# A change to a kernel

A Trainium2 kernel in raw Bass. Each change is traced through the code before it is run; then its result is given, and at the end why.

## The inputs

From the reference program:

~~~python
kernel_name = 'mk_xattn_ffn_d1_seqx_r4_8832a4'
~~~

The reference program's inputs, by name, type and shape:

~~~text
x: float32 [16, 128, 256]
ctx_1024: float32 [16, 128, 256]
L0_xattn_w_q: float32 [256, 256]
L0_xattn_b_q: float32 [256]
L0_xattn_w_k: float32 [256, 256]
L0_xattn_b_k: float32 [256]
L0_xattn_w_v: float32 [256, 256]
L0_xattn_b_v: float32 [256]
L0_xattn_w_o: float32 [256, 256]
L0_xattn_b_o: float32 [256]
L0_ffn_W_fc: float32 [1024, 256]
L0_ffn_W_proj: float32 [256, 1024]
~~~

## The kernel

This version passes the check below. Parts that the changes do not touch are left out, as marked.

~~~python
import concourse.bass as bass
import numpy as np
from concourse import mybir
from contextlib import ExitStack
def layout():
    batches, seq, model, heads, ffn = 16, 128, 256, 16, 1024
    return batches, seq, model, heads, model // heads, ffn
def spikes_of(y, steps, beta, threshold):
    beta, threshold = np.float32(beta), np.float32(threshold)
    mem, count = np.float32(0.0), 0
    for _ in range(steps):
        reset = np.float32(mem > threshold)
        mem = beta * mem + y - reset * threshold
        count += int(mem > threshold)
    return count
def spike_levels(steps, beta, threshold):
    levels = []
    for j in range(steps):
        below = int(np.float32(0.0).view(np.int32))
        above = int(np.float32(steps * threshold).view(np.int32))
        while above - below > 1:
            middle = (below + above) // 2
            if spikes_of(np.int32(middle).view(np.float32), steps, beta, threshold) > j:
                above = middle
            else:
                below = middle
        levels.append(float(np.int32(below).view(np.float32)))
    return levels
def xattn_ffn_program(nc, x, ctx_t, wq_t, wk_t, wv_t, wo_t, wfc_t, wproj_t, qk_bias, b_v, b_o, out):
    F32, F32R = mybir.dt.float32, mybir.dt.float32r
    BF16, F16, I32 = mybir.dt.bfloat16, mybir.dt.float16, mybir.dt.int32
    ALU = mybir.AluOpType
    ACT = mybir.ActivationFunctionType
    AX = mybir.AxisListType
    B, S, D, H, DH, F = layout()
    P = 128
    GB = 2
    G = B // GB
    GT = GB * S
    C = D // P
    FC = F // P
    FI = FC // 2
    HQ = 4
    NQ = H // HQ
    GQ = GB * NQ
    PARTS = 3
    KINDS = 2
    PART_ROWS = [[0, 0, 0, 1, 1, 2], [0, 1, 2, 0, 1, 0]]
    BLOCKS = len(PART_ROWS[0])
    ROWS = BLOCKS * DH
    ROWS_M = ROWS + PARTS
    QKB = 3
    VB = 3
    PB = 3
    HBUF = 4
    VW = PARTS * DH + 1
    HB = H // 2
    STEPS, BETA, THRESHOLD = 5, 0.9, 1.0
    LEVELS = spike_levels(STEPS, BETA, THRESHOLD)
    EPS = 1e-5
    WARM_UP, WARM, WARM_ROWS = 56, 8, 32
    SCALE = DH ** -0.5
    T_S1, T_MAX, T_MSPLIT, T_MT = -8, -7, -4, -3
    T_ST, T_PLO, T_PV, T_OEV, T_OT, T_OP = 0, 1, 2, 6, 7, 8
    T_NORM1, T_CTX, T_XT = -22, -17, -20
    T_QK = [-13, -14]
    T_V, T_XB = -10, 3
    T_DEV2, T_NORM2, T_XT2 = 13, 14, 16
    T_G = [18, 20, 22, 24]
    T_H = [21, 23, 25, 27]
    T_Y, T_LIF, T_FIN = 27, [29, 30, 31, 32, 33], 34
    LEAD_NORM, LEAD_XT, LEAD_V = [0, -5, -4], [0, -5, -3], [0, 2]
    LEAD_XB = [-3, -3] + [1] * (G - 2)
    LEAD_QK, LEAD_V_C = [[0, 0, 2, 2], [0, 1]], [-2, 2]
    T_STATS1, T_DEV1, T_WV, T_WO = [-17, -5, -1, 4, 12, 20, 28], [-15, -4, 0, 7, 15, 23, 31], -15, -2
    STATS1_LOAD = [1, 2, 2, 3, 3, 3, 3]
    T_FC, T_PROJ = 0, 1
    PLO_DVE = (0, 2)
    def plo_on_dve(i):
        return i % NQ in PLO_DVE
    FILL = T_G[0] - T_S1 - 2
    FILL_GROUPS, T_AHEAD = 4, -6
    QUARTERS = range(min(T_NORM1, T_CTX), (G - 1) * GQ + T_FIN + 1)
    def at(u, start, step, count):
        i, rest = divmod(u - start, step)
        return i if rest == 0 and 0 <= i < count else None
    def group_at(u, start):
        return at(u, start, GQ, G)
    def lead_at(u, start, lead):
        for g in range(G):
            if u == start + GQ * g - (lead[g] if g < len(lead) else 0):
                return g
        return None
    def batch_at(u, start):
        return at(u, start, NQ, B)
    def quarter_at(u, start):
        return at(u, start, 1, B * NQ)
    ctx = ExitStack()
    with ctx:
        def sb(name, shape, dt):
            return ctx.enter_context(nc.sbuf_tensor(name, shape, dt))
        def pb(name, shape, dt):
            return ctx.enter_context(nc.psum_tensor(name, shape, dt))
        def sem(name):
            return ctx.enter_context(nc.semaphore(name))
        X = sb("X", [P, B, D], F32)
        xn = sb("xn", [P, GB, D], F32)
        xn2 = sb("xn2", [P, GB, D], F32)
        xt_hi = sb("xt_hi", [P, C, GT], F32R)
        xt_lo = sb("xt_lo", [P, C, GT], F32R)
        ctx_raw = sb("ctx_raw", [P, C, GT], F32)
        ctx_hi = sb("ctx_hi", [P, C, GT], F32R)
        ctx_lo = sb("ctx_lo", [P, C, GT], F32R)
        qk_rest = sb("qk_rest", [P, KINDS, C, GT], F32)
        parts = sb("parts", [P, KINDS, PARTS, C, GT], BF16)
        H8 = H // C
        K_first = sb("K_first", [P, C, GT], F32)
        Q_first = sb("Q_first", [P, H8, C, GT], F32)
        Q = sb("Q", [P, QKB, H, GT], BF16)
        K = sb("K", [P, QKB, H, GT], BF16)
        V = sb("V", [P, VB, GB, H, VW], BF16)
        v_rest = sb("v_rest", [P, GB, D], F32)
        row_max = sb("row_max", [P, 3, H], F32)
        m_rest = sb("m_rest", [P, H], F32)
        m_parts = sb("m_parts", [P, PARTS, H], BF16)
        m_rows = sb("m_rows", [PARTS * H, 2, S], BF16)
        prob = sb("prob", [P, PB, HQ * S], F32)
        prob_hi, prob_lo = prob[:, :, :].bitcast(BF16)[:, :, 1::2], prob[:, :, :].bitcast(F16)[:, :, 0::2]
        inv_sum = sb("inv_sum", [P, H], F32)
        att = sb("att", [P, D], F32)
        att_hi = sb("att_hi", [P, C, S], F32R)
        att_lo = sb("att_lo", [P, C, S], F32R)
        x2_hi = sb("x2_hi", [P, C, GT], F32R)
        x2_lo = sb("x2_lo", [P, C, GT], F32R)
        h_act = sb("h_act", [P, HBUF, 2, GT], F32)
        y_in = sb("y_in", [P, GB, D], F32)
        spikes = sb("spikes", [P, GB, D], F32)
        w_sizes = [("k", C, D), ("q", C, D), ("v", C, D), ("o", C, D), ("fc", C, F), ("proj", FC, D)]
        q_space = Q[:, QKB - 1, :, :].rearrange("p h t -> p (h t)").bitcast(F32)
        W_raw = {n: q_space[:, C * D * i:C * D * (i + 1)].rearrange("p (c w) -> p c w", c=C)
                 for i, (n, c, w) in enumerate(w_sizes[0:4])}
        W_raw.update({n: sb(f"w_{n}_raw", [P, c, w], F32)[:, :, :] for n, c, w in w_sizes[4:]})
        W_hi = {n: sb(f"w_{n}_hi", [P, c, w], F32R) for n, c, w in w_sizes[0:5]}
        W_lo = {n: sb(f"w_{n}_lo", [P, c, w], F32R) for n, c, w in w_sizes[0:5]}
        WS = 512
        W_SLICES = C * F // WS
        bias_qk = sb("bias_qk", [P, 2 * C], F32)
        of_head = sb("of_head", [P, H8], F32)
        bias_v = sb("bias_v", [P, C], F32)
        bias_v_wide = sb("bias_v_wide", [P, C, P], F32)
        bias_o = sb("bias_o", [P, D], F32)
        ident = sb("ident", [P, P], F32)
        ident_bf = sb("ident_bf", [P, P], BF16)
        stats = sb("stats", [P, 2, B, 6], F32)
        mean_var = sb("mean_var", [P, 2, B, 2], F32)
        var_eps = sb("var_eps", [P, 2, B], F32)
        exponent = sb("exponent", [P, B], F32)
        rstd = sb("rstd", [P, 2, B], F32)
        shift = sb("shift", [P, 2, B], F32)
        p_s = pb("p_s", [P, HQ, S], F32)
        p_st = pb("p_st", [P, HQ * S], F32)
        p_o = pb("p_o", [P, 2, 512], F32)
# ... lines 163 to 171 left out
        def p_qk(kind, g, m):
            if kind == 0 and g < FILL_GROUPS:
                return p_y[:, m, :]
            return p_mm[:, GT * m:GT * (m + 1)]
        def y_bank(g, k):
            return p_mm[:, 0:D] if g == G - 1 and k else p_y[:, k, :]
        def scores(i):
            if i < FILL and i % 2:
                return p_g[:, :, :].rearrange("p j (h s) -> p (j h) s", s=S)
            return p_s[:, :, :]
        def scores_read(i):
            return i if i > FILL else i - 1
        x_in = [sem(f"x_in_{i}") for i in range(4)]
        ctx_in, w_in = sem("ctx_in"), {n: sem(f"w_in_{n}") for n, _, _ in w_sizes}
# ... lines 186 to 204 left out
        st_done, exp_done, plo_done, plo_pool_done, pv_done = (
            sem(n) for n in ("st_done", "exp_done", "plo_done", "plo_pool_done", "pv_done"))
        inv_done = sem("inv_done")
# ... lines 208 to 214 left out
        def w_slice(w, n, s):
            whole = w[n] if w is W_raw else w[n][:, :, :]
            return whole.rearrange("p c w -> p (c w)")[:, WS * s:WS * (s + 1)]
        block = ctx.enter_context(nc.Block())
        @block.sync
        def _(sp):
            def load_w(n, w):
                sp.dma_start(W_raw[n], w.rearrange("(c p) w -> p c w", p=P)).then_inc(w_in[n], 16)
            def load_x(b0, b1, done):
                sp.dma_start(X[:, b0:b1, :], x[b0:b1, :, :].rearrange("b s d -> s b d")).then_inc(done, 16)
            def load_ctx(g):
                if g:
                    sp.wait_ge(ctx_hi_done, g)
                    sp.wait_ge(ctx_lo_done, g)
                sp.dma_start(ctx_raw[:, :, :], ctx_t[:, GT * g:GT * (g + 1)].rearrange("(c p) t -> p c t", p=P))\
                    .then_inc(ctx_in, 16)
# ... lines 231 to 246 left out
            for u in QUARTERS:
                n = batch_at(u, T_MT)
                if n:
                    sp.wait_ge(mcopy_done, n + 1)
# ... lines 251 to 253 left out
                for kind in range(KINDS):
                    g = lead_at(u, T_QK[kind] + 2, LEAD_QK[kind])
                    if g:
                        if g == QKB - 1:
# ... lines 258 to 261 left out
                        if g >= QKB:
                            sp.wait_ge(st_done, GQ * (g - QKB + 1))
                        for part, ready in enumerate((qk_a[kind], qk_b[kind], qk_c[kind])):
                            sp.wait_ge(ready, C * g if part == 0 else g)
                            for r, p in enumerate(PART_ROWS[kind]):
                                if p == part:
                                    dst = (Q, K)[kind][r:ROWS:BLOCKS, g % QKB, :, :]
                                    sp.dma_start(dst.rearrange("d (h m) t -> d h (m t)", m=C),
                                                 parts[:, kind, part, :, :].rearrange("p m t -> p (m t)"))\
                                        .then_inc(stacked[kind], 16)
                g = group_at(u, T_CTX + 2)
                if g and g + 1 < G:
                    load_ctx(g + 1)
                if u == T_QK[0] + 2:
                    load_w("o", wo_t)
                    load_w("fc", wfc_t)
                if u == T_PROJ:
                    load_w("proj", wproj_t)
                g = group_at(u, T_FIN)
                if g is not None:
                    if g < G - 1:
                        sp.wait_ge(fin_done, g + 1)
                        sp.dma_start(out[GB * g:GB * (g + 1), :, :].rearrange("b s d -> s b d"),
                                     X[:, GB * g:GB * (g + 1), :]).then_inc(out_done, 16)
                    else:
                        for k in range(GB):
                            sp.wait_ge(fin_done, g + k + 1)
# ... lines 289 to 291 left out
        def _(pool):
            msplit_steps = [0]
            def msplit_tick(ins):
                msplit_steps[0] += 1
                ins.then_inc(msplit_step, 1)
                pool.wait_ge(msplit_step, msplit_steps[0])
            rstd_steps = [0]
            def rstd_tick(ins):
                rstd_steps[0] += 1
                ins.then_inc(rstd_step, 1)
                pool.wait_ge(rstd_step, rstd_steps[0])
            def deviation(k, b0, b1, done):
                v, y, t = (a[:, k, b0:b1] for a in (var_eps, rstd, shift))
                rstd_tick(nc.gpsimd.tensor_scalar(v, mean_var[:, k, b0:b1, 1], EPS, None, ALU.add))
                rstd_tick(nc.gpsimd.tensor_tensor(y, v, exponent[:, 0:b1 - b0], ALU.pow))
                rstd_tick(nc.gpsimd.tensor_tensor(t, mean_var[:, k, b0:b1, 0], y, ALU.mult))
                nc.gpsimd.tensor_scalar(t, t, -1.0, None, ALU.mult).then_inc(done, 1)
            def ones_of_k():
                pool.wait_ge(v_ones_done, 1)
                rows = K[ROWS:ROWS_M, 0, :, :].rearrange("p h t -> p (h t)").bitcast(F32)
                two_ones = float(np.array([0x3f803f80], np.uint32).view(np.float32)[0])
                nc.gpsimd.memset(rows, two_ones).then_inc(k_ones_done, 1)
                pool.wait_ge(k_ones_done, 1)
# ... lines 315 to 324 left out
            for u in QUARTERS:
                i = quarter_at(u, T_PLO)
                if i is not None and not plo_on_dve(i):
                    pool.wait_ge(exp_done, i + 1)
                    nc.gpsimd.tensor_tensor(prob_lo[:, i % PB, :], prob[:, i % PB, :], prob_hi[:, i % PB, :],
                                            ALU.subtract).then_inc(plo_pool_done, 1)
                n = batch_at(u, T_MSPLIT)
                if n is not None:
                    pool.wait_ge(max_done, NQ * (n + 1))
                    if n:
                        pool.wait_ge(mt_done, n)
# ... lines 336 to 340 left out
                    nc.gpsimd.tensor_tensor(m_parts[:, 2, :], m_rest[:, :], m_parts[:, 1, :],
                                            ALU.subtract).then_inc(msplit_done, 1)
                g = group_at(u, T_CTX + 1)
                if g is not None and g != 1:
                    pool.wait_ge(ctx_hi_done, g + 1)
                    if g:
                        pool.wait_ge(v_done, g)
                    nc.gpsimd.tensor_tensor(ctx_lo[:, :, :], ctx_raw[:, :, :], ctx_hi[:, :, :].bitcast(F32),
                                            ALU.subtract).then_inc(ctx_lo_done, 1)
                g = lead_at(u, T_V + 3, LEAD_V_C)
                if g is not None:
                    pool.wait_ge(v_b, g + 1)
# ... lines 353 to 355 left out
                    nc.gpsimd.tensor_tensor(V[:, g % VB, :, :, 2 * DH:3 * DH], rest,
                                            V[:, g % VB, :, :, DH:2 * DH], ALU.subtract).then_inc(v_c, 1)
                g = lead_at(u, T_XB, LEAD_XB)
                if g is not None:
                    if g == 0:
# ... lines 361 to 365 left out
                for kind in range(KINDS):
                    g = lead_at(u, T_QK[kind] + 2, LEAD_QK[kind])
                    if g:
                        pool.wait_ge(qk_b[kind], g)
                        nc.gpsimd.tensor_tensor(parts[:, kind, 2, :, :], qk_rest[:, kind, :, :],
                                                parts[:, kind, 1, :, :], ALU.subtract).then_inc(qk_c[kind], 1)
                for g in range(1, G):
                    if u == T_DEV1[g - 1]:
                        pool.wait_ge(aggr1_done, GB * (g + 1))
                        deviation(0, GB * g, GB * (g + 1), dev1_done)
                g = group_at(u, T_DEV2)
                if g is not None:
                    pool.wait_ge(aggr2_done, GB * (g + 1))
                    deviation(1, GB * g, GB * (g + 1), dev2_done)
        @block.scalar
        def _(act):
            def copy(dst, src):
                return nc.scalar.activation(dst, src, ACT.Copy)
            def split_hi(n, s):
                act.wait_ge(w_in[n], 16)
                copy(w_slice(W_hi, n, s), w_slice(W_raw, n, s)).then_inc(w_hi_done[n], 1)
            def normalise(dst, k, b, done):
                nc.scalar.activation(dst, X[:, b, :], ACT.Identity, bias=shift[:, k, b:b + 1],
                                     scale=rstd[:, k, b:b + 1]).then_inc(done, 1)
# ... lines 390 to 392 left out
            for u in QUARTERS:
                i = quarter_at(u, T_ST)
                if i is not None:
                    act.wait_ge(st_done, i + 1)
# ... lines 397 to 399 left out
                for j in range(FI):
                    g = group_at(u, T_G[j] + 1)
                    if g is not None:
                        i = FI * g + j
                        act.wait_ge(relu_done, i + 1)
                        nc.scalar.activation(h_act[:, i % HBUF, :, :], h_act[:, i % HBUF, :, :],
                                             ACT.Square).then_inc(sq_done, 1)
                g = group_at(u, T_Y)
                if g is not None and g < G - 1:
                    act.wait_ge(h_done, FI * (g + 1))
                    if g:
                        act.wait_ge(count_done, STEPS * g)
                    copy(y_in[:, :, :], p_y[:, :, :]).then_inc(y_done, 1)
                for kind in range(KINDS):
                    g = lead_at(u, T_QK[kind] + 1, LEAD_QK[kind])
                    if g:
                        act.wait_ge(qk_r[kind], C * g)
                        copy(parts[:, kind, 1, :, :], qk_rest[:, kind, :, :]).then_inc(qk_b[kind], 1)
                g = lead_at(u, T_V + 2, LEAD_V)
                if g is not None:
                    act.wait_ge(v_r, g + 1)
                    copy(V[:, g % VB, :, :, DH:2 * DH], v_rest[:, :, :].rearrange("p k (h d) -> p k h d", h=H))\
                        .then_inc(v_b, 1)
                n = batch_at(u, T_OT)
                if n is not None:
                    act.wait_ge(ot_done, n + 1)
# ... lines 426 to 428 left out
                for j in range(FI):
                    g = group_at(u, T_G[j])
                    if g is not None:
                        i = FI * g + j
# ... lines 433 to 435 left out
                        nc.scalar.activation(h_act[:, i % HBUF, :, :], p_g[:, :, :], ACT.Relu).then_inc(relu_done, 1)
                g = group_at(u, T_CTX)
                if g:
                    act.wait_ge(ctx_in, 16 * (g + 1))
                    act.wait_ge(v_done, g)
                    copy(ctx_hi[:, :, :], ctx_raw[:, :, :]).then_inc(ctx_hi_done, 1)
                for kind in range(KINDS):
                    g = lead_at(u, T_QK[kind], LEAD_QK[kind])
                    if g is not None:
                        act.wait_ge(qk_done[kind], g + 1)
# ... lines 446 to 454 left out
                        for m in range(C):
                            nc.scalar.activation(parts[:, kind, 0, m, :], p_qk(kind, g, m), ACT.Identity,
                                                 bias=bias_qk[:, C * kind + m:C * kind + m + 1]).then_inc(qk_a[kind], 1)
                g = lead_at(u, T_V, LEAD_V)
                if g is not None:
                    act.wait_ge(v_done, g + 1)
                    if g >= VB:
                        act.wait_ge(pv_done, GQ * (g - VB + 1))
                    copy(V[:, g % VB, :, :, 0:DH], p_v).then_inc(v_a, 1)
                g = group_at(u, T_XT2)
                if g is not None:
                    act.wait_ge(xt2_done, g + 1)
                    if g:
                        act.wait_ge(g_done, FI * g)
                    copy(x2_hi[:, :, :], p_t[:, :].rearrange("p (c t) -> p c t", c=C)).then_inc(xt2_hi, 1)
                g = lead_at(u, T_XT, LEAD_XT)
                if g is not None:
                    act.wait_ge(xt_done, g + 1)
                    if g:
                        act.wait_ge(qk_done[0], g)
                    copy(xt_hi[:, :, :], p_t[:, :].rearrange("p (c t) -> p c t", c=C)).then_inc(xt_hi_done, 1)
                n = batch_at(u, T_MT)
                if n is not None:
                    act.wait_ge(mt_done, n + 1)
# ... lines 479 to 481 left out
                    if n == 0:
                        act.wait_ge(mcopy_done, n + 1)
                        act.dma_start(Q[ROWS:ROWS_M, 0, :, S * n:S * (n + 1)], m_rows[:, n % 2, :]).then_inc(mrow_in, 16)
                g = lead_at(u, T_NORM1, LEAD_NORM)
                if g is not None:
                    act.wait_ge(dev1_done, g + 1)
                    if g:
                        act.wait_ge(xt_done, g)
                    for k in range(GB):
                        normalise(xn[:, k, :], 0, GB * g + k, xn_done)
                g = group_at(u, T_NORM2)
                if g is not None:
                    act.wait_ge(dev2_done, g + 1)
# ... lines 495 to 507 left out
        def _(dve):
            norm_steps = [0]
            def norm_tick(ins):
                norm_steps[0] += 1
                ins.then_inc(norm_step, 1)
            def norm_settle():
                if norm_steps[0]:
                    dve.wait_ge(norm_step, norm_steps[0])
            def split_lo(n, s):
                dve.wait_ge(w_hi_done[n], s + 1)
                nc.vector.tensor_tensor(w_slice(W_lo, n, s), w_slice(W_raw, n, s),
                                        w_slice(W_hi, n, s).bitcast(F32), ALU.subtract).then_inc(w_lo_done[n], 1)
            def statistics(b0, b1):
                for b in range(b0, b1):
                    norm_tick(nc.vector.bn_stats(stats[:, 0, b, :], X[:, b, :]))
            def aggregate(b0, b1):
                norm_settle()
                for b in range(b0, b1):
                    nc.vector.bn_aggr(mean_var[:, 0, b, :], stats[:, 0, b, :]).then_inc(aggr1_done, 1)
            def count_spikes(u):
                for t in range(STEPS):
                    g = group_at(u, T_LIF[t])
                    if g is None or g == G - 1:
                        continue
                    if t:
                        dve.wait_ge(count_done, STEPS * g + t)
                        ins = nc.vector.scalar_tensor_tensor(out=spikes[:, :, :], in0=y_in[:, :, :], scalar=LEVELS[t],
                                                             in1=spikes[:, :, :], op0=ALU.is_gt, op1=ALU.add)
                    else:
                        dve.wait_ge(y_done, g + 1)
                        if g:
# ... lines 539 to 566 left out
            for u in QUARTERS:
                if T_S1 - 1 <= u < T_S1 - 1 + NQ:
                    dve.wait_ge(of_head_done, 1)
                    dve.wait_ge(q_first_raw, C)
                    for h8 in range(HQ // C * (u - T_S1 + 1), HQ // C * (u - T_S1 + 2)):
                        nc.vector.tensor_scalar(Q_first[:, h8, :, :], qk_rest[:, 0, :, :], of_head[:, h8:h8 + 1], None,
                                                ALU.mult).then_inc(q_first_done, 1)
                n = batch_at(u, T_OEV)
                if n is not None:
                    dve.wait_ge(pv_done, NQ * (n + 1))
                    if n:
                        dve.wait_ge(ot_done, n)
                    nc.vector.reciprocal(inv_heads, p_heads[:, :, :, PARTS * DH]).then_inc(inv_done, 1)
                    nc.vector.tensor_reduce(att_heads, p_heads[:, :, :, 0:PARTS * DH].rearrange("p b h (a d) -> p b h d a", a=PARTS),
                                            AX.X, ALU.add).then_inc(o_read, 1)
                i = quarter_at(u, T_MAX)
                if i is not None:
                    n, q = divmod(i, NQ)
                    if q == 0 and n >= 3:
                        dve.wait_ge(msplit_done, n - 2)
                    dve.wait_ge(s_done, i + 1)
                    nc.vector.tensor_reduce(row_max[:, n % 3, HQ * q:HQ * (q + 1)], scores(i),
                                            AX.X, ALU.max).then_inc(max_done, 1)
                n = batch_at(u, T_OP + 1)
                if n is not None:
                    dve.wait_ge(o_done, n + 1)
                    dve.wait_ge(xb_done, n // GB + 1)
                    nc.vector.tensor_tensor(X[:, n, :], p_mm[:, 0:D], X[:, n, :], ALU.add).then_inc(x1_done, 1)
                n = batch_at(u, T_OT + 1)
                if n is not None:
                    dve.wait_ge(ot_hi, n + 1)
                    nc.vector.tensor_tensor(att_lo[:, :, :], p_t[:, 0:D].rearrange("p (c s) -> p c s", c=C),
                                            att_hi[:, :, :].bitcast(F32), ALU.subtract).then_inc(ot_lo, 1)
                g = lead_at(u, T_V + 1, LEAD_V)
                if g is not None:
                    if g:
                        dve.wait_ge(v_c, g)
                    dve.wait_ge(v_a, g + 1)
                    nc.vector.tensor_tensor(v_rest[:, :, :].rearrange("p k (h d) -> p k h d", h=H), p_v,
                                            V[:, g % VB, :, :, 0:DH], ALU.subtract).then_inc(v_r, 1)
                    if g == 0:
                        dve.wait_ge(ctx_hi_done, 2)
                        dve.wait_ge(v_done, 1)
                        nc.vector.tensor_tensor(ctx_lo[:, :, :], ctx_raw[:, :, :], ctx_hi[:, :, :].bitcast(F32),
                                                ALU.subtract).then_inc(ctx_lo_done, 1)
                if u == T_WO + 4:
                    dve.wait_ge(bias_o_in, 16)
                    dve.wait_ge(bias_product, 1)
                    nc.vector.tensor_tensor(bias_o[:, :], p_mm[:, 0:D], bias_o[:, :], ALU.add).then_inc(bias_o_done, 1)
                for kind in range(KINDS):
                    g = lead_at(u, T_QK[kind] + 1, LEAD_QK[kind])
                    if g:
                        if g > 1:
                            dve.wait_ge(qk_c[kind], g - 1)
                        if g == 1 and kind == 0:
                            dve.wait_ge(q_first_done, H8)
                        dve.wait_ge(qk_a[kind], C * g)
                        for m in range(C):
                            nc.vector.scalar_tensor_tensor(out=qk_rest[:, kind, m, :], in0=p_qk(kind, g, m),
                                                           scalar=bias_qk[:, C * kind + m:C * kind + m + 1],
                                                           in1=parts[:, kind, 0, m, :],
                                                           op0=ALU.add, op1=ALU.subtract).then_inc(qk_r[kind], 1)
                g = group_at(u, T_FIN)
                if g == G - 1:
                    for k in range(GB):
                        finish_batch(k)
                elif g is not None:
                    dve.wait_ge(count_done, STEPS * (g + 1))
                    xs = X[:, GB * g:GB * (g + 1), :]
                    nc.vector.scalar_tensor_tensor(out=xs, in0=spikes[:, :, :],
                                                   scalar=1.0 / STEPS, in1=xs, op0=ALU.mult,
                                                   op1=ALU.add).then_inc(fin_done, 1)
                g = lead_at(u, T_XT + 1, LEAD_XT)
                if g is not None:
                    dve.wait_ge(xt_hi_done, g + 1)
                    nc.vector.tensor_tensor(xt_lo[:, :, :], p_t[:, :].rearrange("p (c t) -> p c t", c=C),
                                            xt_hi[:, :, :].bitcast(F32), ALU.subtract).then_inc(xt_lo_done, 1)
                g = group_at(u, T_XT2 + 1)
                if g is not None:
                    dve.wait_ge(xt2_hi, g + 1)
                    nc.vector.tensor_tensor(x2_lo[:, :, :], p_t[:, :].rearrange("p (c t) -> p c t", c=C),
                                            x2_hi[:, :, :].bitcast(F32), ALU.subtract).then_inc(xt2_lo, 1)
                i = quarter_at(u, T_PLO)
                if i is not None and plo_on_dve(i):
                    dve.wait_ge(exp_done, i + 1)
                    nc.vector.tensor_tensor(prob_lo[:, i % PB, :], prob[:, i % PB, :], prob_hi[:, i % PB, :],
                                            ALU.subtract).then_inc(plo_done, 1)
                n = batch_at(u, T_OP + 1)
                if n is not None:
                    dve.wait_ge(x1_done, n + 1)
                    nc.vector.bn_stats(stats[:, 1, n, :], X[:, n, :]).then_inc(stats2_done, 1)
                    dve.wait_ge(stats2_done, n + 1)
                    nc.vector.bn_aggr(mean_var[:, 1, n, :], stats[:, 1, n, :]).then_inc(aggr2_done, 1)
                for g in range(1, G):
                    if u == T_STATS1[g - 1]:
                        dve.wait_ge(x_in[STATS1_LOAD[g - 1]], 16)
                        statistics(GB * g, GB * (g + 1))
                        aggregate(GB * g, GB * (g + 1))
                n = batch_at(u, T_OEV)
                if n is not None:
                    dve.wait_ge(inv_done, n + 1)
                    dve.wait_ge(o_read, n + 1)
                    nc.vector.tensor_tensor(att_heads, att_heads, inv_heads.unsqueeze(3).to_broadcast([P, 2, HB, DH]),
                                            ALU.mult).then_inc(att_done, 1)
                count_spikes(u)
                if u == T_WV:
                    split_lo("v", 0)
                if u == T_WO:
                    dve.wait_ge(bias_v_in, 16 * C)
                    nc.vector.tensor_copy(bias_v_wide[:, :, :],
                                          bias_v[:, :].unsqueeze(2).to_broadcast([P, C, P])).then_inc(bias_wide_done, 1)
                if u == T_WO + 1:
                    split_lo("o", 0)
                if T_FC + 1 <= u < T_FC + 1 + W_SLICES:
                    split_lo("fc", u - T_FC - 1)
        @block.tensor
        def _(pe):
            t_reader, mm_reader = [], []
            def free(reader):
                if reader:
                    pe.wait_ge(*reader)
            def product(dst, w, x, first, last):
                nc.tensor.matmul(dst, w[0], x[0], start=first, stop=False)
                nc.tensor.matmul(dst, w[0], x[1], start=False, stop=False)
                return nc.tensor.matmul(dst, w[1], x[0], start=False, stop=last)
            def transposed(src):
                for c in range(C):
                    for k in range(GB):
                        cols = slice(GT * c + S * k, GT * c + S * (k + 1))
                        last = nc.tensor.transpose(p_t[:, cols], src[:, k, P * c:P * (c + 1)], ident[:, :])
                return last
            pe.wait_ge(ident_done, 2)
            for _ in range(WARM_UP):
                nc.tensor.matmul(p_s[:, 0, :], ident_bf[:, :], ident_bf[:, :], start=True, stop=True)
            def warm(count):
                for _ in range(count):
                    nc.tensor.matmul(p_o[:, 0, HB * VW:512], ident_bf[:, :], ident_bf[:, 0:512 - HB * VW], start=True, stop=True)
            def scores_step(u):
                i = quarter_at(u, T_S1)
                if i is not None:
                    n, q = divmod(i, NQ)
                    g, k = divmod(n, GB)
                    toks = slice(S * k, S * (k + 1))
                    if i < NQ:
                        pe.wait_ge(k_first_done, C)
                        pe.wait_ge(q_first_done, HQ // C * (i + 1))
                    if g and q == 0 and k == 0:
                        for s in stacked:
                            pe.wait_ge(s, 16 * BLOCKS * g)
                    if i >= 2:
                        pe.wait_ge(max_done, scores_read(i))
                    for h in range(HQ):
                        h8, m = divmod(HQ * q + h, C)
                        if g == 0:
                            weights, moving = Q_first[:, h8, m, toks], K_first[:, m, toks]
                        else:
                            weights, moving = (a[0:ROWS, g % QKB, HQ * q + h, toks] for a in (Q, K))
                        last = nc.tensor.matmul(scores(i)[:, h, :], weights, moving, start=True, stop=True)
                    last.then_inc(s_done, 1)
            for u in QUARTERS:
                i = quarter_at(u, T_ST)
                if i is not None:
                    n, q = divmod(i, NQ)
                    g, k = divmod(n, GB)
                    if i == 0:
                        warm(WARM_ROWS)
                    if q == 0:
                        pe.wait_ge(mrow_in, 16 * (n + 1))
                        if i == 0:
                            pe.wait_ge(k_ones_done, 1)
                        if i == GQ:
                            pe.wait_ge(k_ones_copied, 16 * (QKB - 1))
                    if i:
                        pe.wait_ge(exp_done, i)
                    toks = slice(S * k, S * (k + 1))
                    if g == 0:
                        if i == 0:
                            pe.wait_ge(zero_done, 2)
                        nc.tensor.matmul(p_st[:, :], K[0:ROWS_M, g, 0, 0:S], Q[0:ROWS_M, g, HQ * q:HQ * (q + 1), toks],
                                         start=True, stop=False)
                        for h in range(HQ):
                            h8, m = divmod(HQ * q + h, C)
                            last = nc.tensor.matmul(p_st[:, S * h:S * (h + 1)], K_first[:, m, toks],
                                                    Q_first[:, h8, m, toks], start=False, stop=h == HQ - 1)
                    else:
                        for h in range(HQ):
                            last = nc.tensor.matmul(p_st[:, S * h:S * (h + 1)],
                                                    K[0:ROWS_M, g % QKB, HQ * q + h, toks],
                                                    Q[0:ROWS_M, g % QKB, HQ * q + h, toks],
                                                    start=True, stop=True)
                    last.then_inc(st_done, 1)
                if T_AHEAD <= u < T_G[0]:
                    scores_step(u)
                for i in range(FI):
                    g = group_at(u, T_G[i])
                    if g is not None:
                        if g == 0 and i == 0:
                            pe.wait_ge(w_lo_done["fc"], W_SLICES)
                            pe.wait_ge(max_done, FILL)
                        if i == 0:
                            pe.wait_ge(xt2_lo, g + 1)
                        if FI * g + i:
                            pe.wait_ge(relu_done, FI * g + i)
                        for j in range(2):
                            cols = slice(P * (2 * i + j), P * (2 * i + j + 1))
                            for c in range(C):
                                last = product(p_g[:, j, :], (W_hi["fc"][:, c, cols], W_lo["fc"][:, c, cols]),
                                               (x2_hi[:, c, :], x2_lo[:, c, :]), c == 0, c == C - 1)
                        last.then_inc(g_done, 1)
                for i in range(FI):
                    g = group_at(u, T_H[i])
                    if g is not None:
                        if g == 0 and i == 0:
                            pe.wait_ge(w_in["proj"], 16)
                            pe.wait_ge(qk_r[0], C * (FILL_GROUPS - 1))
                        if i == 0 and g:
                            pe.wait_ge(y_done, g)
                        pe.wait_ge(sq_done, FI * g + i + 1)
                        buf = (FI * g + i) % HBUF
                        def share(j, k):
                            return nc.tensor.matmul(y_bank(g, k), h_act[:, buf, j, S * k:S * (k + 1)],
                                                    W_raw["proj"][:, 2 * i + j, :],
                                                    start=2 * i + j == 0 and (k == 0 or g == G - 1),
                                                    stop=2 * i + j == FC - 1 and (k == GB - 1 or g == G - 1))
                        if FI * g + i == FI * G - 1:
                            for k in range(GB):
                                for j in range(2):
                                    last = share(j, k)
                                last.then_inc(h_done, 1)
                        else:
                            for j in range(2):
                                for k in range(GB):
                                    last = share(j, k)
                            last.then_inc(h_done, 1)
                for kind in range(KINDS):
                    g = lead_at(u, T_QK[kind], LEAD_QK[kind])
                    if g is not None:
                        name = ("q", "k")[kind]
                        if g == 0:
                            pe.wait_ge(w_lo_done[name], 1)
                        pe.wait_ge((xt_lo_done, ctx_lo_done)[kind], g + 1)
                        src = ((xt_hi, xt_lo), (ctx_hi, ctx_lo))[kind]
                        if kind == 1 or g >= FILL_GROUPS:
                            free(mm_reader)
                        elif g == 1:
                            pe.wait_ge(q_first_raw, C)
                        elif g:
                            pe.wait_ge(qk_r[kind], C * (g - 1))
                        for m in range(C):
                            cols = slice(P * m, P * (m + 1))
                            for c in range(C):
                                last = product(p_qk(kind, g, m),
                                               (W_hi[name][:, c, cols], W_lo[name][:, c, cols]),
                                               (src[0][:, c, :], src[1][:, c, :]), c == 0, c == C - 1)
                        last.then_inc(qk_done[kind], 1)
                        if kind == 1 or g >= FILL_GROUPS:
                            mm_reader = (qk_r[kind], C * g) if g else (k_first_done, C)
                g = lead_at(u, T_V, LEAD_V)
                if g is not None:
                    if g == 0:
                        pe.wait_ge(w_lo_done["v"], 1)
                    free(mm_reader)
                    for k in range(GB):
                        toks = slice(S * k, S * (k + 1))
                        for c in range(C):
                            last = product(p_mm[:, D * k:D * (k + 1)], (ctx_hi[:, c, toks], ctx_lo[:, c, toks]),
                                           (W_hi["v"][:, c, :], W_lo["v"][:, c, :]), c == 0, c == C - 1)
                    last.then_inc(v_done, 1)
                    mm_reader = (v_r, g + 1)
                n = batch_at(u, T_OT)
                if n is not None:
                    pe.wait_ge(att_done, n + 1)
                    free(t_reader)
                    for c in range(C):
                        last = nc.tensor.transpose(p_t[:, S * c:S * (c + 1)], att[:, P * c:P * (c + 1)], ident[:, :])
                    last.then_inc(ot_done, 1)
                    t_reader = (ot_lo, n + 1)
                if u == T_WO + 3:
                    pe.wait_ge(w_in["o"], 16)
                    pe.wait_ge(bias_wide_done, 1)
                    free(mm_reader)
                    for c in range(C):
                        last = nc.tensor.matmul(p_mm[:, 0:D], bias_v_wide[:, c, :], W_raw["o"][:, c, :],
                                                start=c == 0, stop=c == C - 1)
                    last.then_inc(bias_product, 1)
                    mm_reader = (bias_o_done, 1)
                n = batch_at(u, T_OP)
                if n is not None:
                    if n == 0:
                        pe.wait_ge(w_lo_done["o"], 1)
                    pe.wait_ge(ot_lo, n + 1)
                    free(mm_reader)
                    for c in range(C):
                        last = product(p_mm[:, 0:D], (att_hi[:, c, :], att_lo[:, c, :]),
                                       (W_hi["o"][:, c, :], W_lo["o"][:, c, :]), c == 0, c == C - 1)
                    last.then_inc(o_done, 1)
                    mm_reader = (x1_done, n + 1)
                g = group_at(u, T_XT2)
                if g is not None:
                    pe.wait_ge(xn2_done, GB * (g + 1))
                    free(t_reader)
                    transposed(xn2).then_inc(xt2_done, 1)
                    t_reader = (xt2_lo, g + 1)
                g = quarter_at(u, T_S1)
                g = None if g is None else g // GQ
                if g and u < T_G[0] and not any(group_at(u, t) is not None for t in (*T_QK, T_V)):
                    warm(WARM)
                if not T_AHEAD <= u < T_G[0]:
                    scores_step(u)
                i = quarter_at(u, T_PV)
                if i is not None:
                    n, q = divmod(i, NQ)
                    g, k = divmod(n, GB)
                    if q == 0 and n:
                        pe.wait_ge(o_read, n)
                    if q == 0 and k == 0:
                        pe.wait_ge(v_c, g + 1)
                        if g == 0:
                            pe.wait_ge(v_ones_done, 1)
                    on_dve = sum(plo_on_dve(j) for j in range(i + 1))
                    if plo_on_dve(i):
                        pe.wait_ge(plo_done, on_dve)
                    else:
                        pe.wait_ge(plo_pool_done, i + 1 - on_dve)
                    for j in range(HQ):
                        bank, h = divmod(HQ * q + j, HB)
                        v = V[:, g % VB, k, HQ * q + j, :]
                        nc.tensor.matmul(p_heads[:, bank, h, :], prob_hi[:, i % PB, S * j:S * (j + 1)], v,
                                         start=True, stop=False)
                        last = nc.tensor.matmul(p_heads[:, bank, h, :], prob_lo[:, i % PB, S * j:S * (j + 1)], v,
                                                start=False, stop=True)
                    last.then_inc(pv_done, 1)
                g = lead_at(u, T_XT, LEAD_XT)
                if g is not None:
                    if g == 0:
                        pe.wait_ge(ident_done, 1)
                    pe.wait_ge(xn_done, GB * (g + 1))
                    free(t_reader)
                    transposed(xn).then_inc(xt_done, 1)
                    t_reader = (xt_lo_done, g + 1)
                n = batch_at(u, T_MT)
                if n is not None:
                    if n == 0:
                        pe.wait_ge(ident_done, 2)
                    pe.wait_ge(msplit_done, n + 1)
                    free(t_reader)
                    nc.tensor.transpose(p_t_bf[0:PARTS * H, 0:S], m_parts[:, :, :].rearrange("p a h -> p (a h)"),
                                        ident_bf[:, :]).then_inc(mt_done, 1)
                    t_reader = (mcopy_done, n + 1)
def kernel(**inputs):
    import concourse.bacc as bacc
    from concourse.bass_utils import run_bass_kernel_spmd
    B, S, D, H, DH, F = layout()
    C = D // 128
    a = {n: np.asarray(v) for n, v in inputs.items()}
    def by_dim(w):
        return w.reshape(H // C, C, DH, -1).transpose(1, 2, 0, 3).reshape(D, -1)
    b_q = by_dim(a["L0_xattn_b_q"][:, None]).reshape(C, 128)
    b_k = by_dim(a["L0_xattn_b_k"][:, None]).reshape(C, 128)
    arrays = {
        "x": a["x"],
        "ctx_t": a["ctx_1024"].reshape(B * S, D).T,
        "wq_t": by_dim(a["L0_xattn_w_q"]).T,
        "wk_t": by_dim(a["L0_xattn_w_k"]).T,
        "wv_t": a["L0_xattn_w_v"].T,
        "wo_t": a["L0_xattn_w_o"].T,
        "wfc_t": a["L0_ffn_W_fc"].T,
        "wproj_t": a["L0_ffn_W_proj"].T,
        "qk_bias": np.concatenate([b_q, b_k]).T,
        "b_v": a["L0_xattn_b_v"],
        "b_o": a["L0_xattn_b_o"],
    }
    arrays = {n: np.ascontiguousarray(v) for n, v in arrays.items()}
    nc = bacc.Bacc("TRN2", target_bir_lowering=False, num_devices=1)
    args = [nc.dram_tensor(n, v.shape, mybir.dt.from_np(v.dtype), kind="ExternalInput").ap()
            for n, v in arrays.items()]
    out = nc.dram_tensor("out", (B, S, D), mybir.dt.float32, kind="ExternalOutput").ap()
    xattn_ffn_program(nc, *args, out)
    r = run_bass_kernel_spmd(nc, [arrays], core_ids=[0])
    return r.results[0]["out"]
~~~

## The check

Each version is built for the chip and then run in the instruction-level simulator with its race detector on. The run must end, and the outputs must be finite and agree with the reference within bounds. A version can fail by a data race, a semaphore race, a deadlock, NaN or inf, wrong values, a read of memory that it has not written, or a refusal by the build. The simulator fills memory that was never written with NaN and refuses most reads of bytes that still belong to an earlier tile.

## Change 1, to the kernel above

~~~diff
--- before.py
+++ after.py
@@ -58,7 +58,7 @@
     STEPS, BETA, THRESHOLD = 5, 0.9, 1.0
     LEVELS = spike_levels(STEPS, BETA, THRESHOLD)
     EPS = 1e-5
-    WARM_UP, WARM, WARM_ROWS = 56, 8, 32
+    WARM_UP, WARM, WARM_LIGHT, WARM_ROWS = 56, 12, 24, 32
     SCALE = DH ** -0.5
     T_S1, T_MAX, T_MSPLIT, T_MT = -8, -7, -4, -3
     T_ST, T_PLO, T_PV, T_OEV, T_OT, T_OP = 0, 1, 2, 6, 7, 8
@@ -701,6 +701,10 @@
             def warm(count):
                 for _ in range(count):
                     nc.tensor.matmul(p_o[:, 0, HB * VW:512], ident_bf[:, :], ident_bf[:, 0:512 - HB * VW], start=True, stop=True)
+            def keep_warm(u):
+                loaded = any(lead_at(u, t, lead) is not None for t, lead in zip((*T_QK, T_V, T_XT), (*LEAD_QK, LEAD_V, LEAD_XT)))
+                loaded = loaded or batch_at(u, T_OP) is not None
+                warm(WARM if loaded else WARM_LIGHT)
             def scores_step(u):
                 i = quarter_at(u, T_S1)
                 if i is not None:
@@ -867,10 +871,8 @@
                     free(t_reader)
                     transposed(xn2).then_inc(xt2_done, 1)
                     t_reader = (xt2_lo, g + 1)
-                g = quarter_at(u, T_S1)
-                g = None if g is None else g // GQ
-                if g and u < T_G[0] and not any(group_at(u, t) is not None for t in (*T_QK, T_V)):
-                    warm(WARM)
+                if 0 <= u < T_G[0] and u % NQ == 1:
+                    keep_warm(u)
                 if not T_AHEAD <= u < T_G[0]:
                     scores_step(u)
                 i = quarter_at(u, T_PV)
@@ -913,6 +915,8 @@
                     nc.tensor.transpose(p_t_bf[0:PARTS * H, 0:S], m_parts[:, :, :].rearrange("p a h -> p (a h)"),
                                         ident_bf[:, :]).then_inc(mt_done, 1)
                     t_reader = (mcopy_done, n + 1)
+                if 0 <= u < T_G[0] and u % NQ != 1:
+                    keep_warm(u)
 def kernel(**inputs):
     import concourse.bacc as bacc
     from concourse.bass_utils import run_bass_kernel_spmd
~~~

### Trace

1. The diff, hunk by hunk.
 - Constants: `WARM` goes from 8 to 12, and `WARM_LIGHT = 24` is new.
 - New helper `keep_warm(u)`: it picks 12 or 24 and calls the unchanged `warm`, which writes `p_o[:, 0, HB * VW:512]` and reads `ident_bf`.
 - The old gated `warm(WARM)`, between the `xn2` transposes and PV, is removed with its two assignments to `g`. In its place is `keep_warm(u)` for `0 <= u < T_G[0] and u % NQ == 1`.
 - At the end of the TensorE loop body, after the `m_parts` transpose, there is `keep_warm(u)` for the other residues of `u`.
 No wait or increment is added or removed.

2. Names and shapes. `zip((*T_QK, T_V, T_XT), (*LEAD_QK, LEAD_V, LEAD_XT))` pairs -13 with `[0, 0, 2, 2]`, -14 with `[0, 1]`, -10 with `[0, 2]` and -20 with `[0, -5, -3]`. That is four against four, and each second item is a list that `lead_at` can index. `batch_at(u, T_OP)` returns an index or None. A zero index is handled by `is not None`. Everything is build-time Python and only sets a count, so a misjudged "loaded" quarter costs time, not correctness.

3. Operand legality. `VW = 3*16+1 = 49` and `HB = 8`, so `HB * VW = 392`. The output is columns 392 to 511 of bank 0 of `p_o`, 120 fp32 columns within one 2 KiB bank. The moving operand is `ident_bf[:, 0:120]`, bf16 like the stationary one. `ident_bf` is first read by the 56 warm-up matmuls, after `pe.wait_ge(ident_done, 2)` on this same queue, so its bytes exist long before `u = 0`.

4. The removed `g`. Do later lines need it? The PV block sets `g, k = divmod(n, GB)` itself, and the `T_XT` block sets `g = lead_at(...)` before use. `scores_step` has its own local `g`. Nothing reads the removed value.

5. Accumulation bits. Each warm matmul has `start=True`. The Trainium skill's PSUM page says this clears has_written over the whole 2 KiB bank on the written quadrants, so columns 0 to 391 of bank 0 are affected too. Is a group open there? PV issues, per head, `start=True, stop=False` from `prob_hi`, and immediately the `start=False, stop=True` partner from `prob_lo`. Both calls of `keep_warm` sit outside that loop, before the PV block or after it. No group in bank 0 is half-finished when a warm matmul issues. Data in the other columns is untouched, since only bits are cleared.

6. Bank conflict with VectorE. The reader of `p_heads` at `T_OEV` waits `pv_done >= NQ * (n + 1)`, then runs the `reciprocal` and the `tensor_reduce`, the latter incrementing `o_read`. `p_heads` is indexed by bank and head, with its definition in left-out lines. PV into it is split by `divmod(HQ * q + j, HB)`, which matches the two banks of `p_o`. The danger window runs on TensorE from the PV that brings `pv_done` to 4(n+1) until a wait on `o_read >= n+1`. Same bank, different columns would still collide.

7. Where the window lies. PV of quarter i is at `u = 2 + i`. Batch 0 uses u = 2..5, batch 1 u = 6..9, batch 2 u = 10..13 and batch 3 u = 14..17. The window opens after PV at u = 5, 9, 13, 17. It closes at `pe.wait_ge(o_read, n)`, met at u = 6 for n = 1 (value 1), u = 10 (2), u = 14 (3) and u = 18 (4), inside the PV block before its matmuls.

8. First trips. At u = 0 the warm is at the end. `quarter_at(0, T_PV)` is None, so no PV has happened and nobody reads bank 0. At u = 1 the warm is at the early place, still before any PV. At u = 2, 3, 4 it follows PV 0, 1, 2, leaving `pv_done` at most 3, while the reader needs 4.

9. The boundary u = 5. Here `5 % 4 == 1`, so the warm stands before PV 3, when `pv_done` cannot exceed 3. The reader is released by PV 3's last matmul, issued after the warm matmuls. The Trainium skill's TensorE page has matmuls starting and completing in program order, so `pv_done = 4` implies the warm writes have landed. Is anything of `keep_warm` left at the end of u = 5? The condition `u % NQ != 1` is false there, so no.

10. The boundary u = 6. The old gate skipped it, because `T_V + 16 = 6`. The new one warms there, at the end of the body. PV 4 has q = 0, n = 1, so TensorE has passed `wait_ge(o_read, 1)` before reaching the warm. The `reciprocal` is covered as well: it precedes the `tensor_reduce` on VectorE's FIFO queue, though queue order alone would be a weak proof of its completion. Could it still read bank 0? PV 4 itself overwrites the same bank behind the same wait, and the VectorE page has the next operation starting only once the earlier pipeline empties unless it is not held. Both operations read the same `p_heads` start and `o_read` is attached to the later one, so the warm write is no less ordered than PV 4's write just ahead of it.

11. Middle and last trips. At u = 9 the warm precedes PV 7; at u = 10 it follows the wait for `o_read` 2. At u = 13 it precedes PV 11; at u = 14 it follows the wait for 3. At u = 15 and 16, `pv_done` is at most 15. At u = 17 it precedes PV 15, and u = 18 fails `u < T_G[0] = 18`. Every call lies outside the window.

12. Deadlock. The added matmuls wait on nothing and increment nothing. They only delay the stream behind them, so no cycle can arise. The semaphore counts `pv_done`, `mt_done` and `s_done` keep their values.

13. Other banks: the warm does not touch `p_t`, `p_mm`, `p_st` or `p_s`. The left-out lines for PSUM views could hide another use of the spare columns. The printed `warm(WARM_ROWS)` at u = 0 and the old calls already write the same slice, and its contents are read nowhere in the printed code.

14. Weighing. The riskiest new access is the warm write at u = 6, 10, 14 into bank 0, which VectorE has just been reading. `if q == 0 and n: pe.wait_ge(o_read, n)` in front of it closes it, and the split on `u % NQ == 1` keeps u = 5, 9, 13, 17 before the releasing PV. The forecast is that the version passes.

Verdict before the run: it passes the check (chance of passing: 95 in 100).

### Result

The version passed the check. It also gave the right result on a Trainium2 chip.

## Why change 1 passed

A near version failed with a data race:

~~~text
PsumBankConflict: PSUM bank conflict (core 0): DVE READ(p_o) and the earlier PE WRITE(p_o) both use PSUM bank 2, partitions 0-31, and nothing orders them: the earlier instruction is PE instruction #425 and engine DVE is only synchronized with PE instructions through #406.
Prior Instruction I-2769 :  PE Matmult out=[dt.float32@p_o_set+392:[[1024, 128], [1, 120]]] in=[dt.bfloat16@ident_bf_set:[[128, 128], [1, 120]], dt.bfloat16@ident_bf_set:[[128, 128], [1, 128]]] start_tensor_calc=True stop_tensor_calc=True tile_size=(128, 128) tile_position=(0, 0) 
[cut]
~~~

From that version to this one:

~~~diff
--- before.py
+++ after.py
@@ -702,4 +702,8 @@
                 for _ in range(count):
                     nc.tensor.matmul(p_o[:, 0, HB * VW:512], ident_bf[:, :], ident_bf[:, 0:512 - HB * VW], start=True, stop=True)
+            def keep_warm(u):
+                loaded = any(lead_at(u, t, lead) is not None for t, lead in zip((*T_QK, T_V, T_XT), (*LEAD_QK, LEAD_V, LEAD_XT)))
+                loaded = loaded or batch_at(u, T_OP) is not None
+                warm(WARM if loaded else WARM_LIGHT)
             def scores_step(u):
                 i = quarter_at(u, T_S1)
@@ -868,4 +872,6 @@
                     transposed(xn2).then_inc(xt2_done, 1)
                     t_reader = (xt2_lo, g + 1)
+                if 0 <= u < T_G[0] and u % NQ == 1:
+                    keep_warm(u)
                 if not T_AHEAD <= u < T_G[0]:
                     scores_step(u)
@@ -910,8 +916,6 @@
                                         ident_bf[:, :]).then_inc(mt_done, 1)
                     t_reader = (mcopy_done, n + 1)
-                if 0 <= u < T_G[0]:
-                    loaded = any(lead_at(u, t, lead) is not None for t, lead in zip((*T_QK, T_V, T_XT), (*LEAD_QK, LEAD_V, LEAD_XT)))
-                    loaded = loaded or batch_at(u, T_OP) is not None
-                    warm(WARM if loaded else WARM_LIGHT)
+                if 0 <= u < T_G[0] and u % NQ != 1:
+                    keep_warm(u)
 def kernel(**inputs):
     import concourse.bacc as bacc
~~~

VectorE reads `p_heads` (in `p_o`) with the `T_OEV` pair after `dve.wait_ge(pv_done, NQ * (n + 1))`. The last PV of a batch issues at u = 5, 9, 13, 17 and brings `pv_done` to 4, 8, 12, 16. From then until `pe.wait_ge(o_read, n)`, met one quarter later in the PV block, TensorE must keep off those banks. `warm` writes columns 392 to 511 of bank 0 of `p_o`. By the Trainium skill's PSUM page, disjoint columns of one bank and quadrant still collide.

The near version called `warm` at the end of the body for every `0 <= u < T_G[0]`, so at those four quarters it ran after the releasing PV. Its message is that case: a PE write at `p_o_set+392`, 120 columns, instruction #425, against a DVE read synchronized only through #406. Which quarter and which of the two reads is not printed; u = 5 is likely.

Here `if 0 <= u < T_G[0] and u % NQ == 1` puts that quarter's warm matmuls before the PV, so the increment DVE waits on comes after them, and matmuls complete in program order. In the other quarters the end-of-body call is safe: at u = 6, 10, 14 it stands behind the `o_read` wait, and elsewhere the batch's last PV has not issued.

The trace in hindsight. The forecast was right. Steps 6, 7 and 9 decided it: the window opens at u = 5, 9, 13, 17, closes at the `o_read` wait, and `u % NQ == 1` moves the warm ahead of the PV that opens it. The near version's message confirms that this window is real.

Step 10 is false in "read the same `p_heads` start": the `reciprocal` starts at column `PARTS * DH` = 48 of a head and the `tensor_reduce` at column 0. They share only the start partition.

The pass settles, for the simulator's checker, step 10's doubt whether the wait on `o_read` alone covers the `reciprocal`, and step 13's about the left-out PSUM views; the chip run shows only a right result.

To carry over. When filler matmuls are moved or added in a PSUM bank that another engine reads, place each against the increment that releases the reader and the wait that shows the read is over. Spare columns of the same bank give no protection.
